# A change to a kernel

A Trainium2 kernel in raw Bass. Each change is traced through the code before it is run; then its result is given, and at the end why.

## The kernel

This version passes the check below. Parts that the changes do not touch are left out, as marked.

~~~python
import concourse.bass as bass
from concourse import mybir
from contextlib import ExitStack
def build(nc, B, T, HID, H, F, NE, TOPK,
          x, x_t, wq_t, wkv_t, wo_t, rope_cos, rope_sin, gate_w, expert_bias, w_all,
          c_expert, c_token, c_tile, c_tri, out):
    f32, f32r, bf16, i32 = mybir.dt.float32, mybir.dt.float32r, mybir.dt.bfloat16, mybir.dt.int32
    ALU, ACT, AX = mybir.AluOpType, mybir.ActivationFunctionType, mybir.AxisListType
    ds = bass.ds
    P, PLOG = 128, 7
    N = B * T
    D = HID // H
    KC = HID // P
    HG = P // D
    NG = H // HG
    CH = 512
    NCH = N // CH
    QT = T // P
# ... lines 19 to 21 left out
    FP = F // KC
    W3, W2, WW = KC * F, 2 * KC * F, 2 * KC * F + KC * HID
    SCALE = float(D) ** -0.5
# ... lines 25 to 28 left out
    VW = 2 * D + 1
    SR = 3 * D
    assert NSPLIT * SPLIT == (NE + 1) * WW
    def dram(name, shape, dt):
        return nc.dram_tensor(name, shape, dt).ap()
    q_dram = dram("q_dram", (2, NG, HG, D, N), f32)
    k_dram = dram("k_dram", (SR + 1, N), f32)
    v_dram = dram("v_dram", (P, NT, VW), f32)
# ... lines 37 to 43 left out
    def sem(stack, name):
        return stack.enter_context(nc.semaphore(name))
    def sb(stack, name, shape, dt=f32):
        return stack.enter_context(nc.sbuf_tensor(name, shape, dt))
    def wait_alone(eng, s, value):
        eng.wait_ge(s, value)
        eng.sem_inc(s_passed, 1)
    s_passed = sem(top, "s_passed")
    psum = top.enter_context(nc.psum_tensor("psum", [P, 8, 512], f32))
    ident = sb(top, "ident", [P, P])
    identb = sb(top, "identb", [P, P], bf16)
    mask_q = sb(top, "mask_q", [P, P], bf16)
    mask_k = sb(top, "mask_k", [P, HG, P], bf16)
    logits = sb(top, "logits", [P, NT, NE])
    pos = sb(top, "pos", [P, TOPK, NT], i32)
    def projections():
        with ExitStack() as st:
            xt = sb(st, "xt", [P, 2, KC, CH])
            xh = sb(st, "xh", [P, 2, KC, CH], f32r)
            xl = sb(st, "xl", [P, 2, KC, CH], f32r)
# ... lines 64 to 66 left out
            wq = sb(st, "wq", [P, KC, H, 2, D // 2])
            cos = sb(st, "cos", [P, H, D // 2])
            sin = sb(st, "sin", [P, H, D // 2])
            t1 = sb(st, "t1", [P, 2, H, D // 2])
            kst = sb(st, "kst", [SR + 1, 2, CH], f32r)
            vt = sb(st, "vt", [P, CH])
            vst = sb(st, "vst", [P, 2, CH // P, VW], f32r)
            qhi = sb(st, "qhi", [P, 2, CH], f32r)
            qlo = sb(st, "qlo", [P, 2, CH], f32r)
# ... lines 76 to 88 left out
            def _(sp):
# ... lines 90 to 94 left out
                for r in range(2):
                    sp.sem_inc(s_kv[r], 32)
                    sp.sem_inc(s_q[r], 32)
                with sp.Fori(0, NCH // 2) as i:
                    for r in range(2):
                        c = 2 * i + r
                        for g in range(NG):
                            sp.wait_ge(s_ev, UN * c + UN + 2 + g)
                            for part, src in ((0, qhi), (1, qlo)):
                                dst = q_dram[part, g].rearrange("j d n -> (j d) n")
                                sp.dma_start(dst[:, ds(c * CH, CH)], src[:, g % 2, :].bitcast(f32)
                                             ).then_inc(s_q[g % 2], 16)
                        sp.wait_ge(s_ev, UN * c + UN + UN)
                        sp.dma_start(k_dram[:, ds(c * CH, CH)], kst[:, r, :].bitcast(f32)).then_inc(s_kv[r], 16)
                        sp.dma_start(v_dram[:, ds(c * (CH // P), CH // P), :],
# ... lines 110 to 114 left out
            def _(pool):
                x_cols = x_t.rearrange("(c p) n -> p c n", p=P)
                def load(c, r):
                    wait_alone(pool, s_xl, c + 1)
                    pool.dma_start(xt[:, r, :, :], x_cols[:, :, ds(c * CH, CH)]).then_inc(s_x[r], 16)
                load(0, 0)
                load(1, 1)
                pool.memset(ident[:, :], 0.0).then_inc(s_init, 1)
                pool.memset(mask_q[:, :], 0.0).then_inc(s_init, 1)
# ... lines 124 to 126 left out
                pool.affine_select(out=ident[:, :], in_=ident[:, :], compare_op=ALU.not_equal, fill=1.0,
                                   base=0, pattern=[[-1, P]], channel_multiplier=1).then_inc(s_init, 1)
                pool.affine_select(out=mask_q[:, :], in_=mask_q[:, :], compare_op=ALU.is_ge, fill=MASKED,
                                   base=0, pattern=[[-1, P]], channel_multiplier=1).then_inc(s_init, 1)
                pool.affine_select(out=mask_k[:, :, :], in_=mask_k[:, :, :], compare_op=ALU.is_ge, fill=MASKED,
                                   base=0, pattern=[[0, HG], [1, P]], channel_multiplier=-1).then_inc(s_init, 1)
                pool.wait_ge(s_init, 7)
                pool.tensor_copy(identb[:, :], ident[:, :]).then_inc(s_init, 1)
# ... lines 135 to 140 left out
            def _(pe):
                pe.wait_ge(s_rot, 1)
                pe.wait_ge(s_init, 8)
                with pe.Fori(0, NCH // 2) as i:
                    for r in range(2):
                        c = 2 * i + r
                        pe.wait_ge(s_xl, c + 3)
                        for n in range(1 + NG):
                            pe.wait_ge(s_ev, UN * c + n + 1)
                            for k in range(KC):
                                for m, (a, b) in enumerate(((wh, xh), (wl, xh), (wh, xl))):
                                    mm = nc.tensor.matmul(psum[:, n, :], a[:, k, n * P:(n + 1) * P], b[:, r, k, :],
                                                          start=(k == 0 and m == 0), stop=(k == KC - 1 and m == 2))
                            mm.then_inc(s_mm, 1)
                        wait_alone(pe, s_vt, c + 1)
                        wait_alone(pe, s_ev, UN * c + UN)
                        for j in range(CH // P):
                            mm = nc.tensor.transpose(psum[:, NG + 1, j * D:(j + 1) * D],
                                                     vt[SR:P, j * P:(j + 1) * P], ident[SR:P, SR:P])
                        mm.then_inc(s_mm, 1)
# ... lines 161 to 167 left out
            def _(dve):
                dve.sem_inc(s_ev, UN)
                dve.sem_inc(s_xl, 2)
                dve.wait_ge(s_w, 48)
                turned = w[:, :, P:].rearrange("p c (h e d) -> p c h e d", e=2, d=D // 2)
                for k in range(KC):
                    a, b = wq[:, k, :, 0, :], wq[:, k, :, 1, :]
                    for half, (first, second, op) in enumerate(((cos, sin, ALU.subtract), (sin, cos, ALU.add))):
                        n = 2 * k + half
                        if n >= 1:
                            dve.wait_ge(s_step, 3 * n)
                        nc.vector.tensor_tensor(t1[:, 0], a, first[:, :, :], ALU.mult).then_inc(s_step, 1)
                        nc.vector.tensor_tensor(t1[:, 1], b, second[:, :, :], ALU.mult).then_inc(s_step, 1)
                        dve.wait_ge(s_step, 3 * n + 2)
                        nc.vector.tensor_tensor(turned[:, k, :, half, :], t1[:, 0], t1[:, 1], op).then_inc(s_step, 1)
# ... lines 183 to 188 left out
                nc.vector.memset(kst[SR:SR + 1, :, :].bitcast(f32), 1.0).then_inc(s_k, 1)
                nc.vector.memset(vst[:, :, :, D:D + 1].bitcast(f32), 1.0).then_inc(s_k, 1)
# ... lines 191 to 195 left out
                def chunk(c, i, r, prepare):
                    dve.wait_ge(s_kv[r], 32 * i + 32)
                    dve.wait_ge(s_mm, UN * c + MM0 + 1)
                    nc.vector.tensor_copy(kst[0:SR, r, :], psum[0:SR, 0, :]).then_inc(s_k, 1)
                    nc.vector.tensor_copy(vt[SR:P, :], psum[SR:P, 0, :]).then_inc(s_vt, 1)
                    dve.wait_ge(s_k, c + 3)
                    nc.vector.tensor_tensor(kst[2 * D:SR, r, :], psum[2 * D:SR, 0, :],
                                            kst[2 * D:SR, r, :].bitcast(f32), ALU.subtract).then_inc(s_ev, 1)
# ... lines 204 to 210 left out
                    v_turned = psum[:, NG + 1, 0:CH // P * D].rearrange("p (j d) -> p j d", d=D)
                    nc.vector.tensor_copy(vst[:, r, :, 0:D], v_turned).then_inc(s_vh, 1)
                    dve.wait_ge(s_vh, c + 1)
                    nc.vector.tensor_tensor(vst[:, r, :, D + 1:VW], v_turned, vst[:, r, :, 0:D].bitcast(f32),
# ... lines 215 to 218 left out
            def _(act):
# ... lines 220 to 230 left out
                act.sem_inc(s_mm, MM0)
                round_x(0, 0, 0)
                chunks(act, chunk)
    def attention():
        NQ = 2 * QT
        steps = [(Q, s, 2 * s, min(2, Q % QT + 1 - 2 * s)) for Q in range(NQ) for s in range((Q % QT + 2) // 2)]
        NS = len(steps)
        LAG = 3
# ... lines 239 to 256 stand in the diff
            for n, (Qn, _, _, nj) in enumerate(steps):
                side, shifts = [("shift", Q) for Q in shifts], []
                work, time = work + fixed[n], time + nj
                while todo and (first[todo[0][0]] - 3 <= n or n == NS - 2 or
                                (work < rate * time and todo[0][0] <= Qn + LOOK)):
                    Q, e = todo.pop(0)
                    side.append(e)
# ... lines 264 to 279 stand in the diff
        CUTS = 4
        with ExitStack() as st:
            qs = [sb(st, f"qs{r}", [SR + 1, HG, T], f32r) for r in range(2)]
            ks = [sb(st, f"ks{r}", [SR + 1, T], f32r) for r in range(2)]
            vs = [sb(st, f"vs{r}", [P, QT, VW], f32r) for r in range(2)]
            probs = sb(st, "probs", [P, 3, 2, HG * P])
            phi = sb(st, "phi", [P, RING, 2, HG * P], f32r)
            plo = sb(st, "plo", [P, RING, 2, HG * P], f32r)
            o_t = sb(st, "o_t", [VW, 2, HG * P])
            attn = [sb(st, f"attn{r}", [P, QT, HG, D]) for r in range(2)]
            mparts = sb(st, "mparts", [P, MR, HG, T // CH])
            mfull = sb(st, "mfull", [P, MR, HG])
            mrow = sb(st, "mrow", [HG, MR, P], f32r)
            raw = sb(st, "raw", [P, SPLIT])
            whi = sb(st, "whi", [P, SPLIT], f32r)
            wlo = sb(st, "wlo", [P, SPLIT], f32r)
            rden = sb(st, "rden", [P, 2, HG, 1])
            olo = sb(st, "olo", [P, 2, HG, D])
            osum = sb(st, "osum", [P, 2, HG, D])
            s_ld = [sem(st, f"s2_ld{r}") for r in range(2)]
# ... lines 300 to 306 stand in the diff
            score_bank = lambda n: 2 + 2 * (n % 2)
            out_bank = lambda Q: 6 + Q % 2
# ... lines 309 to 314 stand in the diff
                eng.wait_ge(s, (i + (1 if n >= 0 else 0)) * len(mine) + mine.index(m) + 1)
            @block.sync
            def _(sp):
                attn_rows = attn_dram.rearrange("(t p) n -> p t n", p=P)
                def load(i, r):
                    b, g = i // (NG // 2), 2 * (i % (NG // 2)) + r
                    sp.dma_start(ks[r][:, :].bitcast(f32), k_dram[:, ds(b * T, T)]).then_inc(s_ld[r], 16)
                    for row, part in ((0, 0), (D, 1), (2 * D, 0)):
                        src = q_dram[part].rearrange("g j d n -> d g j n")[:, ds(g, 1), :, ds(b * T, T)]
# ... lines 324 to 332 stand in the diff
                    r, q = tile_of(Q)
                    sp.wait_ge(s_read, number(i, more, ("shift", Q)) + 3)
                    sp.wait_ge(s_row, 16 * ((0 if i is None else i * NQ) + Q) + 16)
                    sp.dma_start(qs[r][SR:SR + 1, :, q * P:(q + 1) * P].bitcast(f32),
                                 mrow[:, Q % MR, :].bitcast(f32)).then_inc(s_row, 16)
                def round_(i, more):
                    for kind, Q, *_ in orders[more]:
# ... lines 340 to 346 stand in the diff
                sp.sem_inc(s_at[1], 16)
                sp.sem_inc(s_row, 16)
                load(0, 0)
                load(0, 1)
                for Q in range(TA):
                    shift_row(None, True, Q)
                with sp.Fori(0, ROUNDS - 1) as i:
                    round_(i, True)
                round_(ROUNDS - 1, False)
                for r in range(2):
                    sp.wait_ge(s_at[r], 16 + 16 * ROUNDS)
# ... lines 358 to 388 stand in the diff
                    r, q = tile_of(Q)
                    if s == 0:
                        pe.wait_ge(s_row, 16 * NQ * i + 16 * Q + 32)
                    pe.wait_ge(s_ex, i * NS + n + 1)
                    for jj in range(nj):
                        j = j0 + jj
                        o = psum[:, score_bank(n) + jj, :]
                        mm = nc.tensor.matmul(o, ks[r][:, j * P:(j + 1) * P], qs[r][:, :, q * P:(q + 1) * P],
                                              start=True, stop=(j != q))
                        if j == q:
                            mm = nc.tensor.matmul(o, identb[:, :], mask_k[:, :, :], start=False, stop=True)
                    mm.then_inc(s_sc, 1)
                def values(i, n):
                    Q, s, j0, nj = steps[n]
# ... lines 403 to 409 stand in the diff
                            mm = nc.tensor.matmul(psum[0:VW, out_bank(Q), :], vs[r][:, j, :], part[:, n % RING, jj, :],
                                                  start=(j == 0 and part is phi), stop=(j == q and part is plo))
                    mm.then_inc(s_pv, 1)
                def round_(i, more):
                    after, tail = plans[more]
                    for n in range(NS):
                        scores(i, n)
                        half = len(after[n]) // 2
                        for e in after[n][:half]:
                            side(i, more, e)
                        if n >= LAG:
                            values(i, n - LAG)
                        for e in after[n][half:]:
                            side(i, more, e)
                    for n in range(NS - LAG, NS):
                        values(i, n)
                    for e in tail:
                        side(i, more, e)
                for e in prologue:
                    side(None, True, e)
                with pe.Fori(0, ROUNDS - 1) as i:
                    round_(i, True)
                round_(ROUNDS - 1, False)
            @block.scalar
# ... lines 434 to 440 stand in the diff
                    act.wait_ge(s_sc, i * NS + n + 1)
                    wait_lo(act, i, n - 3)
                    nc.scalar.activation(probs[:, n % 3, 0:nj, :], psum[:, score_bank(n):score_bank(n) + nj, :],
                                         ACT.Exp, scale=SCALE).then_inc(s_ex, 1)
                def round_probs(i, n):
                    nj = steps[n][3]
                    act.wait_ge(s_ex, i * NS + n + 3)
                    act.wait_ge(s_pv, i * NS + n + 1)
                    nc.scalar.activation(phi[:, n % RING, 0:nj, :], probs[:, n % 3, 0:nj, :], ACT.Copy
                                         ).then_inc(s_hi, 1)
# ... lines 451 to 457 stand in the diff
                        round_probs(i, n)
                        for Q in range(NQ):
                            if last_step[Q] + LAG + 1 == n:
                                copy_out(i, Q)
                    for Q in range(NQ):
# ... lines 463 to 469 left out
            def _(pool):
                pool.sem_inc(s_lop, len(by_pool))
                pool.sem_inc(s_ws, 2 * CUTS)
# ... lines 473 to 494 left out
                assert PIECES * len(stages) <= len(by_pool)
                gap = len(by_pool) // (PIECES * len(stages))
                with pool.Fori(0, ROUNDS) as i:
                    for m, n in enumerate(by_pool):
                        wait_alone(pool, s_hi, i * NS + n + 1)
                        rest_of_probs(nc.gpsimd, i, n, s_lop)
                        if m % gap == 0 and m // gap < PIECES * len(stages):
                            stages[m // gap % len(stages)](i * PIECES + m // gap // len(stages))
# ... lines 503 to 539 stand in the diff
                        rest_of_probs(nc.vector, i, n, s_lod)
                dve.sem_inc(s_read, 2)
                dve.sem_inc(s_lod, len(by_dve))
                def round_(i, more):
                    after, tail = plans[more]
                    for n in range(NS):
                        half = len(after[n]) // 2
                        for e in after[n][:half]:
                            side(i, more, e)
                        if n >= 1:
                            rest(i, n - 1)
                        for e in after[n][half:]:
                            side(i, more, e)
                    rest(i, NS - 1)
                    for e in tail:
                        side(i, more, e)
                for e in prologue:
                    side(None, True, e)
                with dve.Fori(0, ROUNDS - 1) as i:
                    round_(i, True)
                round_(ROUNDS - 1, False)
    def post_attention():
        with ExitStack() as st:
# ... lines 563 to 575 left out
            s_ld = [sem(st, f"s3_ld{r}") for r in range(2)]
# ... lines 577 to 583 left out
            def _(sp):
                sp.dma_start(wo[:, :, :], wo_t.rearrange("(c p) n -> p c n", p=P)).then_inc(s_w, 16)
                sp.dma_start(gw[:, :, :], gate_w.rearrange("(c p) n -> p c n", p=P)).then_inc(s_w, 16)
                def load(t, r):
                    sp.wait_ge(s_y, t + 1)
                    sp.dma_start(at[:, r, :], attn_dram[ds(t * P, P), :]).then_inc(s_ld[r], 16)
                    sp.dma_start(xs[:, r, :], x[ds(t * P, P), :]).then_inc(s_ld[r], 16)
                def store(t, r):
                    sp.wait_ge(s_x1, t + 1)
                    sp.dma_start(x1_dram[ds(t * P, P), :], x1[:, r, :]).then_inc(s_st[r], 16)
                sp.sem_inc(s_st[0], 16)
                sp.sem_inc(s_st[1], 16)
                load(0, 0)
                load(1, 1)
                with sp.Fori(0, NT // 2 - 1) as i:
                    for r in range(2):
                        load(2 * i + 2 + r, r)
                        store(2 * i + r, r)
                store(NT - 2, 0)
                store(NT - 1, 1)
# ... lines 604 to 606 left out
            def _(pe):
                def project(t, i, r):
                    pe.wait_ge(s_ld[r], 32 * i + 32)
                    pe.wait_ge(s_ac, t + 1)
                    for k in range(KC):
                        mm = nc.tensor.transpose(psum[:, 0, k * P:(k + 1) * P], at[:, r, k * P:(k + 1) * P], ident[:, :])
                    mm.then_inc(s_ta, 1)
                    pe.wait_ge(s_ac, t + 2)
                    pe.wait_ge(s_y, t + 2)
                    for k in range(KC):
                        mm = nc.tensor.matmul(psum[:, 1, :], att[:, r, k, :], wo[:, k, :],
                                              start=(k == 0), stop=(k == KC - 1))
                    mm.then_inc(s_pr, 1)
                def gate(t, i, r):
                    pe.wait_ge(s_x1, t + 1)
                    pe.wait_ge(s_xc, t + 1)
                    for k in range(KC):
                        mm = nc.tensor.transpose(psum[:, 2, k * P:(k + 1) * P], x1[:, r, k * P:(k + 1) * P], ident[:, :])
                    mm.then_inc(s_tx, 1)
                    pe.wait_ge(s_xc, t + 2)
                    pe.wait_ge(s_gc, t + 1)
                    for k in range(KC):
                        mm = nc.tensor.matmul(psum[:, 3, 0:NE], xt[:, r, k, :], gw[:, k, :],
                                              start=(k == 0), stop=(k == KC - 1))
                    mm.then_inc(s_g, 1)
# ... lines 632 to 642 left out
            def _(act):
# ... lines 644 to 654 left out
                act.sem_inc(s_ac, 1)
                act.sem_inc(s_xc, 1)
# ... lines 657 to 669 left out
            def _(dve):
                def norm(t, i, r):
                    dve.wait_ge(s_pr, t + 1)
                    nc.vector.tensor_tensor(y[:, r, :], psum[:, 1, :], xs[:, r, :], ALU.add).then_inc(s_y, 1)
# ... lines 674 to 678 left out
                    nc.vector.tensor_scalar(mv[:, r, 1:2], mv[:, r, 1:2], EPS, None, ALU.add).then_inc(s_var, 1)
                    dve.wait_ge(s_std, t + 1)
                    nc.vector.reciprocal(rstd[:, r:r + 1], std[:, r:r + 1]).then_inc(s_ln, 1)
                    dve.wait_ge(s_ln, 3 * t + 3)
                    dve.wait_ge(s_st[r], 16 * i + 16)
                    nc.vector.tensor_scalar(x1[:, r, :], y[:, r, :], mv[:, r, 0:1], rstd[:, r:r + 1],
                                            ALU.subtract, ALU.mult).then_inc(s_x1, 1)
# ... lines 686 to 689 left out
                dve.sem_inc(s_y, 2)
                dve.sem_inc(s_gc, 1)
# ... lines 692 to 700 left out
    def expert_tiles(st, name, n_tiles, shared, block, xin, ybuf, score_of, weights_of, s_ld, s_used, s_y, s_st,
# ... lines 702 to 709 left out
        s = {n: sem(st, f"{name}_{n}") for n in names}
        XB, UB, GB, HB, YB = 0, 1, 2, 3, 4
        out_done = s["dn"]
        @block.tensor
        def _(pe):
            def turn_x(t, i, r):
                pe.wait_ge(s_ld[r], 16 * i + 16)
                for k in range(KC):
                    mm = nc.tensor.transpose(psum[:, XB, k * P:(k + 1) * P], xin[:, r, k * P:(k + 1) * P], ident[:, :])
                mm.then_inc(s_used, 1)
            def up(t):
                w = weights_of(pe, t, True)
                pe.wait_ge(s["xlo"], t + 1)
                for bank, col in ((UB, 0), (GB, W3)):
                    for k in range(KC):
                        for n, (a, part) in enumerate(((xh, 0), (xh, 1), (xl, 0))):
                            mm = nc.tensor.matmul(psum[:, bank, 0:F], a[:, k, :], w(P, part, col + k * F, F),
                                                  start=(k == 0 and n == 0), stop=(k == KC - 1 and n == 2))
                mm.then_inc(s["up"], 1)
            def turn_h(t):
                pe.wait_ge(s["h"], t + 1)
                for k in range(KC):
                    mm = nc.tensor.transpose(psum[0:FP, HB, k * P:(k + 1) * P], h[:, k * FP:(k + 1) * FP], ident[:, :])
                mm.then_inc(s["th"], 1)
            def down(t, w):
                pe.wait_ge(s["hlo"], t + 1)
                pe.wait_ge(s_y, t + 1)
                for k in range(KC):
                    for n, (a, part) in enumerate(((hh, 0), (hh, 1), (hl, 0))):
                        mm = nc.tensor.matmul(psum[:, YB, :], a[:, k, :], w(FP, part, W2 + k * HID, HID),
                                              start=(k == 0 and n == 0), stop=(k == KC - 1 and n == 2))
                mm.then_inc(s["dn"], 1)
            pe.sem_inc(s["dn"], 1)
# ... lines 743 to 759 left out
        def _(act):
# ... lines 761 to 794 left out
        def _(dve):
            def gated(t):
                dve.wait_ge(s["silu"], t + 1)
                nc.vector.scalar_tensor_tensor(out=h[:, :], in0=psum[:, GB, 0:F], scalar=score_of(t), in1=gact[:, :],
                                               op0=ALU.mult, op1=ALU.mult).then_inc(s["h"], 1)
# ... lines 800 to 809 left out
            def add_residual(t, i, r):
# ... lines 811 to 814 left out
                nc.vector.tensor_tensor(ybuf[:, r, :], psum[:, YB, :], ybuf[:, r, :], ALU.add).then_inc(s_y, 1)
# ... lines 816 to 832 left out
    def experts():
        NK = NT * TOPK
        with ExitStack() as outer:
# ... lines 836 to 841 left out
            def routing():
                with ExitStack() as st:
# ... lines 844 to 863 left out
                    def _(sp):
# ... lines 865 to 870 left out
                    def _(act):
# ... lines 872 to 874 left out
                    def _(pe):
# ... lines 876 to 881 left out
                    def _(dve):
# ... lines 883 to 891 left out
                        then(v.reduce_max(row["mx"][:, :, 0], logits[:, :, :], axis=AX.X))
                        then(v.tensor_tensor(a["shifted"][:, :, :], logits[:, :, :],
                                             row["mx"][:, :, :].to_broadcast(TE), ALU.subtract))
                        dve.sem_inc(s_exp, 1)
                        dve.wait_ge(s_exp, 2)
                        then(v.reduce_sum(row["sum"][:, :, 0], a["expd"][:, :, :], axis=AX.X))
                        then(v.reciprocal(row["inv"][:, :, :], row["sum"][:, :, :]))
                        then(v.tensor_tensor(a["score"][:, :, :], a["expd"][:, :, :],
                                             row["inv"][:, :, :].to_broadcast(TE), ALU.mult))
                        dve.wait_ge(s_in, 80)
                        then(v.tensor_tensor(a["biased"][:, :, :], a["score"][:, :, :],
                                             ex["bias"][:, :, :].to_broadcast(TE), ALU.add))
                        entries = entry[:, :, :].rearrange("p (t k) e -> p t k e", k=TOPK)
                        for k, oh in enumerate(("oh0", "oh1")):
                            then(v.reduce_max(row["best"][:, :, 0], a["biased"][:, :, :], axis=AX.X))
                            then(v.tensor_tensor(a["eq"][:, :, :], a["biased"][:, :, :],
                                                 row["best"][:, :, :].to_broadcast(TE), ALU.is_equal))
                            then(v.scalar_tensor_tensor(out=a["cand"][:, :, :], in0=a["eq"][:, :, :],
                                                        scalar=-float(NE), in1=ex["iota"][:, :, :].to_broadcast(TE),
# ... lines 911 to 920 left out
                        dve.sem_inc(s_m, 1)
# ... lines 922 to 967 left out
            def shared_expert():
                with ExitStack() as st:
# ... lines 970 to 973 left out
                    s_ld = [sem(st, f"s5_ld{r}") for r in range(2)]
# ... lines 975 to 982 left out
                    def _(sp):
# ... lines 984 to 989 left out
                        def load(t, r):
                            sp.wait_ge(s_used, t + 1)
                            sp.dma_start(xin[:, r, :], x1_dram[ds(t * P, P), :]).then_inc(s_ld[r], 16)
# ... lines 993 to 995 left out
                        def store(t, r):
                            sp.wait_ge(s_y, t + 2)
                            sp.dma_start(y_dram[ds(t * P, P), :], ybuf[:, r, :]).then_inc(s_st[r], 16)
                        sp.sem_inc(s_st[0], 16)
                        sp.sem_inc(s_st[1], 16)
# ... lines 1001 to 1015 left out
                    def _(pool):
# ... lines 1017 to 1029 left out
                    def _(act):
                        act.sem_inc(s_used, 2)
                        act.sem_inc(s_y, 1)
                    @block.tensor
                    def _(pe):
                        pe.wait_ge(s_wl, 32)
                    expert_tiles(st, "e5", NT, True, block, xin, ybuf, lambda t: 1.0, weights_of,
                                 s_ld, s_used, s_y, s_st, residual=s_fill)
            def routed_experts():
                with ExitStack() as st:
# ... lines 1040 to 1042 left out
                    s_ld = [sem(st, f"s6_ld{r}") for r in range(2)]
# ... lines 1044 to 1053 left out
                    def _(act):
                        act.sem_inc(s_used, 2)
                        act.sem_inc(s_y, 1)
# ... lines 1057 to 1060 left out
                    def _(pool):
                        with pool.Fori(0, RT // 2) as i:
                            for r in range(2):
# ... lines 1064 to 1067 left out
                                pool.indirect_dma_start(xin[:, r, :], None, x1_dram,
                                                        bass.IndirectOffsetOnAxis(ap=idx[:, r:r + 1], axis=0)
                                                        ).then_inc(s_ld[r], 16)
                    @block.sync
                    def _(sp):
                        sp.sem_inc(s_st[0], 16)
                        sp.sem_inc(s_st[1], 16)
# ... lines 1075 to 1085 left out
                        def store(t, r):
                            sp.wait_ge(s_y, t + 2)
                            sp.dma_start(r_dram[ds(t * P, P), :], ybuf[:, r, :]).then_inc(s_st[r], 16)
# ... lines 1089 to 1102 left out
    def combine():
        with ExitStack() as st:
# ... lines 1105 to 1113 left out
            s_ld = [sem(st, f"s7_ld{r}") for r in range(2)]
# ... lines 1115 to 1120 left out
            def _(sp):
                with sp.Fori(0, NT // 2) as i:
                    for r in range(2):
                        t = 2 * i + r
                        sp.wait_ge(s_o, t + 1)
                        sp.dma_start(ys[:, r, :], y_dram[ds(t * P, P), :]).then_inc(s_ld[r], 16)
            @block.scalar
            def _(act):
                act.sem_inc(s_st[0], 16)
                act.sem_inc(s_st[1], 16)
                act.sem_inc(s_o, 2)
# ... lines 1132 to 1141 left out
            def _(pool):
# ... lines 1143 to 1154 left out
            def _(dve):
                v = nc.vector
                LN = 5
                with dve.Fori(0, NT // 2) as i:
                    for r in range(2):
                        t = 2 * i + r
                        dve.wait_ge(s_ld[r], 16 * i + 16)
                        dve.wait_ge(s_gt[r], 32 * i + 32)
                        v.tensor_tensor(g0[:, r, :], g0[:, r, :], g1[:, r, :], ALU.add).then_inc(s_ln, 1)
                        dve.wait_ge(s_ln, LN * t + 1)
                        v.tensor_tensor(ys[:, r, :], ys[:, r, :], g0[:, r, :], ALU.add).then_inc(s_ln, 1)
# ... lines 1166 to 1170 left out
                        v.tensor_scalar(mv[:, 1:2], mv[:, 1:2], EPS, None, ALU.add).then_inc(s_var, 1)
                        dve.wait_ge(s_std, t + 1)
                        v.reciprocal(rstd[:, :], std[:, :]).then_inc(s_ln, 1)
                        dve.wait_ge(s_ln, LN * t + 5)
                        dve.wait_ge(s_st[r], 16 * i + 16)
                        v.tensor_scalar(o[:, r, :], ys[:, r, :], mv[:, 0:1], rstd[:, :],
                                        ALU.subtract, ALU.mult).then_inc(s_o, 1)
# ... lines 1178 to 1183 left out
def kernel(**inputs):
# ... lines 1185 to 1190 left out
    B, T, HID = x.shape
    D = a["attn_Wk"].shape[0]
    H = HID // D
    NE, _, F = a["ffn_w1"].shape
    TOPK, P = 2, 128
# ... lines 1196 to 1198 left out
    FP = F // KC
    order = np.concatenate([np.arange(0, D, 2), np.arange(1, D, 2)])
    heads = (np.arange(H)[:, None] * D + order[None, :]).reshape(-1)
    half = D // 2
# ... lines 1203 to 1238 left out
~~~

## The check

Each version is built for the chip and then run in the instruction-level simulator with its race detector on. The run must end, and the outputs must be finite and agree with the reference within bounds. A version can fail by a data race, a semaphore race, a deadlock, NaN or inf, wrong values, a read of memory that it has not written, or a refusal by the build. The simulator fills memory that was never written with NaN and refuses most reads of bytes that still belong to an earlier tile.

## Change 1, to the kernel above

~~~diff
--- before.py
+++ after.py
@@ -239,18 +239,23 @@
         RING = 4
         last_step = {t[0]: n for n, t in enumerate(steps)}
         MR = 8
-        TA = 4
+        TA = 3
         LOOK = min(MR - 2, QT // 2)
         by_pool = [n for n in range(NS) if n % 3 == 2]
         by_dve = [n for n in range(NS) if n % 3 != 2]
+        chunk_width = lambda Q, c: min(CH, Q % QT * P + P - c * CH)
         turn_step = {Q: n + LAG + 2 for Q, n in last_step.items()}
         def max_events(Q):
-            return [("max", Q, h, c) for h in range(HG) for c in range((Q % QT * P + P + CH - 1) // CH)]
+            events = []
+            for c in range((Q % QT * P + P + CH - 1) // CH):
+                heads = min(HG, CH // chunk_width(Q, c))
+                events += [("max", Q, h, c, heads) for h in range(0, HG, heads)]
+            return events
         def plan(more):
             todo = [(Q, e) for Q in range(TA, NQ + (TA if more else 0)) for e in max_events(Q)]
             fixed = [(nj * CH if n in by_dve else 0) + 600 * (n in turn_step.values())
                      for n, (_, _, _, nj) in enumerate(steps)]
-            columns = lambda e: 60 + min(CH, e[1] % QT * P + P - e[3] * CH)
+            columns = lambda e: 60 + e[4] * chunk_width(e[1], e[3])
             rate = (sum(fixed) + sum(columns(e) for _, e in todo)) / sum(t[3] for t in steps)
             first = [n for n, t in enumerate(steps) if t[1] == 0] + [NS + n for n, t in enumerate(steps) if t[1] == 0]
             after, work, time, shifts = [], 0, 0, []
@@ -264,16 +269,17 @@
                     work += columns(e)
                     if not todo or todo[0][0] != Q:
                         shifts.append(Q)
-                side += [("turn", Q) for Q in range(NQ) if turn_step[Q] == n]
+                side = [("turn", Q) for Q in range(NQ) if turn_step[Q] == n] + side
                 after.append(side)
             return after, [("turn", Q) for Q in range(NQ) if turn_step[Q] >= NS]
         prologue = [e for Q in range(TA) for e in max_events(Q) + [("shift", Q)]]
         plans = {more: plan(more) for more in (True, False)}
         orders = {more: [e for side in after for e in side] + tail for more, (after, tail) in plans.items()}
-        A0, NA = len(prologue), len(orders[True])
-        index = {more: {e: n for n, e in enumerate(order)} for more, order in orders.items()}
+        index = {more: {e: n for n, e in enumerate(e for e in order if e[0] != "turn")}
+                 for more, order in orders.items()}
+        A0, NA = len(prologue), len(index[True])
         assert A0 % 2 == 0 and NA % 2 == 0 and NS % 3 == 0 and NS % RING == 0 and NQ % MR == 0
-        assert index[True]["turn", QT - 1] < index[True]["max", NQ, 0, 0]
+        assert orders[True].index(("turn", QT - 1)) < orders[True].index(max_events(NQ)[0])
         ROUNDS = NU // 2
         PIECES = NSPLIT // ROUNDS
         assert NSPLIT % ROUNDS == 0
@@ -300,7 +306,7 @@
             s_side, s_read = sem(st, "s2_side"), sem(st, "s2_read")
             s_sc, s_ex, s_hi = sem(st, "s2_sc"), sem(st, "s2_ex"), sem(st, "s2_hi")
             s_lod, s_lop, s_pv, s_oc = sem(st, "s2_lod"), sem(st, "s2_lop"), sem(st, "s2_pv"), sem(st, "s2_oc")
-            s_mf, s_row, s_turn = sem(st, "s2_mf"), sem(st, "s2_row"), sem(st, "s2_turn")
+            s_mf, s_row, s_trn, s_turn = sem(st, "s2_mf"), sem(st, "s2_row"), sem(st, "s2_trn"), sem(st, "s2_turn")
             s_at = [sem(st, f"s2_at{r}") for r in range(2)]
             s_wl, s_ws, s_wst = sem(st, "s2_wl"), sem(st, "s2_ws"), sem(st, "s2_wst")
             block = st.enter_context(nc.Block())
@@ -309,6 +315,8 @@
             tile_of = lambda Q: (Q % NQ // QT, Q % QT)
             def number(i, more, e):
                 return prologue.index(e) if i is None else A0 + i * NA + index[more][e]
+            def side_bank(i, more, e):
+                return (prologue.index(e) if i is None else index[more][e]) % 2
             def wait_lo(eng, i, n):
                 m = n % NS
                 mine, s = (by_dve, s_lod) if m in by_dve else (by_pool, s_lop)
@@ -324,9 +332,9 @@
                         sp.dma_start(qs[r][row:row + D, :, :].bitcast(f32), src.rearrange("d g j n -> d (g j) n")
                                      ).then_inc(s_ld[r], 16)
                     sp.dma_start(vs[r][:, :, :].bitcast(f32), v_dram[:, ds(b * QT, QT), :]).then_inc(s_ld[r], 16)
-                def store(i, more, r):
+                def store(i, r):
                     b, g = i // (NG // 2), 2 * (i % (NG // 2)) + r
-                    sp.wait_ge(s_read, number(i, more, ("turn", r * QT + QT - 1)) + 3)
+                    sp.wait_ge(s_turn, 4 * NQ * i + 4 * (r * QT + QT) + 8)
                     sp.dma_start(attn_rows[:, ds(b * QT, QT), ds(g * P, P)],
                                  attn[r][:, :, :, :].rearrange("p t j d -> p t (j d)")).then_inc(s_at[r], 16)
                 def shift_row(i, more, Q):
@@ -340,7 +348,7 @@
                         if kind == "shift":
                             shift_row(i, more, Q)
                         elif kind == "turn" and Q % QT == QT - 1:
-                            store(i, more, Q // QT)
+                            store(i, Q // QT)
                             if more:
                                 load(i + 1, Q // QT)
                 sp.sem_inc(s_at[0], 16)
@@ -358,31 +366,34 @@
             @block.tensor
             def _(pe):
                 def side(i, more, e):
-                    n = number(i, more, e)
-                    bank = (prologue.index(e) if i is None else index[more][e]) % 2
-                    Q = e[1]
+                    kind, Q = e[:2]
                     r, q = tile_of(Q)
-                    unit_round = 0 if i is None else i + Q // NQ
-                    pe.wait_ge(s_read, n + 1)
-                    if e[0] == "max":
-                        _, _, h, c = e
-                        if q == 0 and h == 0 and c == 0:
-                            pe.wait_ge(s_ld[r], 80 * unit_round + 80)
-                        w = min(CH, q * P + P - c * CH)
+                    if kind == "turn":
+                        pe.wait_ge(s_oc, i * NQ + Q + 3)
+                        for h in range(HG):
+                            mm = nc.tensor.transpose(psum[:, out_bank(Q), h * VW:(h + 1) * VW],
+                                                     o_t[:, Q % 2, h * P:(h + 1) * P], ident[0:VW, 0:VW])
+                        mm.then_inc(s_trn, 1)
+                        return
+                    bank = side_bank(i, more, e)
+                    if kind == "max":
+                        _, _, h0, c, heads = e
+                        if h0 == 0 and q == 0:
+                            pe.wait_ge(s_ld[r], 80 * (0 if i is None else i + Q // NQ) + 80)
+                        pe.wait_ge(s_read, number(i, more, e) + 1)
+                        w = chunk_width(Q, c)
                         diag = c * CH + w == q * P + P
-                        mm = nc.tensor.matmul(psum[:, bank, 0:w], qs[r][0:SR, h, q * P:(q + 1) * P],
-                                              ks[r][0:SR, c * CH:c * CH + w], start=True, stop=not diag)
-                        if diag:
-                            mm = nc.tensor.matmul(psum[:, bank, w - P:w], identb[:, :], mask_q[:, :],
-                                                  start=False, stop=True)
-                    elif e[0] == "shift":
+                        for m in range(heads):
+                            mm = nc.tensor.matmul(psum[:, bank, m * w:(m + 1) * w],
+                                                  qs[r][0:SR, h0 + m, q * P:(q + 1) * P],
+                                                  ks[r][0:SR, c * CH:c * CH + w], start=True, stop=not diag)
+                            if diag:
+                                mm = nc.tensor.matmul(psum[:, bank, (m + 1) * w - P:(m + 1) * w], identb[:, :],
+                                                      mask_q[:, :], start=False, stop=True)
+                    else:
+                        pe.wait_ge(s_read, number(i, more, e) + 1)
                         pe.wait_ge(s_mf, (0 if i is None else i * NQ) + Q + 1)
                         mm = nc.tensor.transpose(psum[0:HG, bank, 0:P], mfull[:, Q % MR, :], ident[:, :])
-                    else:
-                        pe.wait_ge(s_oc, i * NQ + Q + 3)
-                        for h in range(HG):
-                            mm = nc.tensor.transpose(psum[:, bank, h * VW:(h + 1) * VW],
-                                                     o_t[:, Q % 2, h * P:(h + 1) * P], ident[0:VW, 0:VW])
                     mm.then_inc(s_side, 1)
                 def scores(i, n):
                     Q, s, j0, nj = steps[n]
@@ -403,7 +414,7 @@
                     r, q = tile_of(Q)
                     wait_lo(pe, i, n)
                     if s == 0:
-                        pe.wait_ge(s_oc, i * NQ + Q + 1)
+                        pe.wait_ge(s_turn, 4 * NQ * i + 4 * Q + 3)
                     for jj in range(nj):
                         j = j0 + jj
                         for part in (phi, plo):
@@ -434,7 +445,7 @@
             def _(act):
                 def copy_out(i, Q):
                     act.wait_ge(s_pv, i * NS + last_step[Q] + RING + 1)
-                    act.wait_ge(s_turn, 3 * NQ * i + 3 * Q + 1)
+                    act.wait_ge(s_turn, 4 * NQ * i + 4 * Q + 1)
                     nc.scalar.activation(o_t[:, Q % 2, :], psum[0:VW, out_bank(Q), :], ACT.Copy).then_inc(s_oc, 1)
                 def exps(i, n):
                     nj = steps[n][3]
@@ -451,7 +462,7 @@
                 act.sem_inc(s_ex, 2)
                 act.sem_inc(s_pv, RING)
                 act.sem_inc(s_oc, 2)
-                act.sem_inc(s_turn, 6)
+                act.sem_inc(s_turn, 8)
                 with act.Fori(0, ROUNDS) as i:
                     for n in range(NS):
                         exps(i, n)
@@ -503,37 +514,38 @@
             @block.vector
             def _(dve):
                 def side(i, more, e):
-                    n = number(i, more, e)
-                    bank = (prologue.index(e) if i is None else index[more][e]) % 2
-                    Q = e[1]
+                    kind, Q = e[:2]
                     r, q = tile_of(Q)
+                    if kind == "turn":
+                        if q == 0:
+                            dve.wait_ge(s_at[r], 16 * i + 16)
+                        dve.wait_ge(s_trn, i * NQ + Q + 1)
+                        turned = psum[:, out_bank(Q), 0:HG * VW].rearrange("p (h v) -> p h v", v=VW)
+                        nc.vector.reciprocal(rden[:, Q % 2, :, :], turned[:, :, D:D + 1]).then_inc(s_turn, 1)
+                        nc.vector.tensor_copy(olo[:, Q % 2, :, :], turned[:, :, D + 1:VW]).then_inc(s_turn, 1)
+                        dve.wait_ge(s_turn, 4 * NQ * i + 4 * Q + 10)
+                        nc.vector.tensor_tensor(osum[:, Q % 2, :, :], turned[:, :, 0:D], olo[:, Q % 2, :, :], ALU.add
+                                                ).then_inc(s_turn, 1)
+                        dve.wait_ge(s_turn, 4 * NQ * i + 4 * Q + 11)
+                        nc.vector.tensor_tensor(attn[r][:, q, :, :], osum[:, Q % 2, :, :],
+                                                rden[:, Q % 2, :, :].to_broadcast([P, HG, D]),
+                                                ALU.mult).then_inc(s_turn, 1)
+                        return
+                    n, bank = number(i, more, e), side_bank(i, more, e)
                     dve.wait_ge(s_side, n + 1)
-                    if e[0] == "max":
-                        _, _, h, c = e
-                        w = min(CH, q * P + P - c * CH)
-                        nc.vector.reduce_max(mparts[:, Q % MR, h, c:c + 1], psum[:, bank, 0:w], axis=AX.X
+                    if kind == "max":
+                        _, _, h0, c, heads = e
+                        w = chunk_width(Q, c)
+                        nc.vector.reduce_max(mparts[:, Q % MR, h0:h0 + heads, c],
+                                             psum[:, bank, 0:heads * w].rearrange("p (h w) -> p h w", w=w), axis=AX.X
                                              ).then_inc(s_read, 1)
-                        nchunk = (q * P + P + CH - 1) // CH
-                        if h == HG - 1 and c == nchunk - 1:
+                        if e == max_events(Q)[-1]:
                             dve.wait_ge(s_read, n + 3)
-                            nc.vector.reduce_max(mfull[:, Q % MR, :], mparts[:, Q % MR, :, 0:nchunk], axis=AX.X
+                            nc.vector.reduce_max(mfull[:, Q % MR, :], mparts[:, Q % MR, :, 0:c + 1], axis=AX.X
                                                  ).then_inc(s_mf, 1)
-                    elif e[0] == "shift":
+                    else:
                         nc.vector.tensor_scalar(mrow[:, Q % MR, :], psum[0:HG, bank, 0:P], -1.0, None, ALU.mult
                                                 ).then_inc(s_read, 1)
-                    else:
-                        if q == 0:
-                            dve.wait_ge(s_at[r], 16 * i + 16)
-                        turned = psum[:, bank, 0:HG * VW].rearrange("p (h v) -> p h v", v=VW)
-                        nc.vector.reciprocal(rden[:, Q % 2, :, :], turned[:, :, D:D + 1]).then_inc(s_turn, 1)
-                        nc.vector.tensor_copy(olo[:, Q % 2, :, :], turned[:, :, D + 1:VW]).then_inc(s_turn, 1)
-                        dve.wait_ge(s_turn, 3 * NQ * i + 3 * Q + 8)
-                        nc.vector.tensor_tensor(osum[:, Q % 2, :, :], turned[:, :, 0:D], olo[:, Q % 2, :, :], ALU.add
-                                                ).then_inc(s_turn, 1)
-                        dve.wait_ge(s_turn, 3 * NQ * i + 3 * Q + 9)
-                        nc.vector.tensor_tensor(attn[r][:, q, :, :], osum[:, Q % 2, :, :],
-                                                rden[:, Q % 2, :, :].to_broadcast([P, HG, D]),
-                                                ALU.mult).then_inc(s_read, 1)
                 def rest(i, n):
                     if n in by_dve:
                         dve.wait_ge(s_hi, i * NS + n + 1)
~~~

### Trace

1. Diff, in order.
 - Planner: `TA` 4→3; `chunk_width`; `max_events` groups `heads`; new `columns`; turns go to the front of `side`; `index` omits turns; `A0`, `NA` follow.
 - New semaphore `s_trn`; new `side_bank`.
 - SP `store` waits on `s_turn` instead of `s_read`.
 - PE `side`: turns transpose into `out_bank(Q)` (banks 6, 7) and increment `s_trn`; max events fill one bank with several heads.
 - PE `values`: `s_oc` wait becomes `s_turn >= 4*NQ*i + 4*Q + 3`.
 - ACT: `copy_out` uses `4*Q + 1`; initial `s_turn` is 8.
 - DVE `side`: turns read `out_bank(Q)` and make four `s_turn` increments; grouped `reduce_max`.

2. Shapes. `vt[SR:P]` with SR = 3D is transposed into D columns, so P - SR = D, giving D = 32, HG = 4, VW = 65. A turn fills 4·65 = 260 fp32 columns, within one 512-column bank. Max events use `heads * w`: 4·128, 2·256, 1·384, 1·512, all at most 512.

3. Are the parity asserts kept? The prologue Q = 0, 1, 2 gives 1 + 2 + 4 max events plus 3 shifts, 10, even. For 16 query tiles per unit the max events number 140 per unit, 280 plus 32 shifts, even. With turns removed from `index`, consecutive side events alternate banks 0 and 1, and `s_read >= n + 1` (2 given at the start) means event n-2 was read. This closes.

4. Does each head's start flag in a shared bank harm another head? The Trainium skill's PSUM page says `first_mm` clears bits over the bank, not data. Head m finishes its matmul and its mask matmul before head m+1 starts, on disjoint columns, so no finished sum is added to later. Correct.

5. `mparts`: the last event of a Q has h0 last and c last; `s_read >= n + 3` counts its own reduce, and `0:c + 1` covers all chunks written. In earlier chunks `heads` is 1, so all four heads were written. Correct.

6. `s_turn` counts. Before turn Q of round i the value is 8 + 4(i·NQ + Q). Reciprocal and copy give +2, matching the wait at +10; the add gives +11; the multiply +12. `store` waits 4·NQ·i + 4(r·QT + QT) + 8, exactly turn r·QT + QT - 1 complete. `values` for Q needs 4Q + 3 = 8 + 4(Q-2) + 3, the last PSUM read of turn Q-2. `copy_out` needs 4Q + 1, the reciprocal of Q-2, after `s_trn`. Memory ordering on banks 6 and 7 is therefore covered.

7. The new `values` wait makes PE wait for DVE on turn Q-2, which itself needs PE's transposes. Does PE always issue turn Q-2 first? `turn_step[Q-2] = last_step[Q-2] + 5`. `values` for the first step f of Q is issued at loop step f + 3 = last_step[Q-1] + 4. If Q-1 has a single step, these are the same loop step. There PE runs `after[n][:half]`, then `values(i, n - LAG)`, then the remainder, with `half = len(after[n]) // 2`. The turn is first in the list, so it precedes only if the list has at least two entries. A list of one gives half = 0 and the turn comes after the wait.

8. Single-step tiles have q = 0 or 1, so the same-step cases are Q = 2, QT+1 and QT+2. T is not printed, but the asserts `NS % 3 == 0`, `NS % RING == 0`, `NQ % MR == 0` admit QT = 4 (NS 12) or 16 (NS 144) and reject 8 (NS 40).

9. QT = 4: last steps are 0, 1, 3, 5, 6, 7, 9, 11. Turn 5 has step 12 = NS, so it is in `tail`. `values(i, 10)`, the first step of Q = 7, runs in `range(NS - LAG, NS)` before the tail and waits for turn 5. PE stops for ever.

10. QT = 16, Q = 2, step 5, `more` True. Every max event costs 572 except 444 at q%4 == 2. DVE blocks number 90 per unit. Rate = (92160 + 18600 + 156064)/272 = 981. Work reaches 8820 against 9810 at n = 5, so two Q = 5 events join turn 0: length 3, half 1. Turn 0 precedes `values(2)`; fine. For `more` False the rate is (266824 - 3492)/272 = 968.1, budget 9681; still fine.

11. QT = 16, Q = 17, step 76: turn 15. Q = 20 starts at 78, so its events are forced out by n = 75. If they finish there, the shift stands at 76, and the list is `[turn 15, shift 20]`, half 1. At 75 under the False rate the work without all of Q20 must be tested: total with Q20 is 140308 against 142·968.1 = 137475; without its last event 139736 is still above budget, so only the force completes it, at 75. Fine.

12. QT = 16, Q = 18, step 77: turn 16 has step 72 + 5 = 77, and the first step of Q18 is 74, so `values(i, 74)` is also at 77. Work through n = 77 with Q3..Q20 taken: max 78032 - 3492 + 3492 + 2288 + 2860 = 83180; DVE blocks 96·512 = 49152; 17 turns 10200; total 142532.
 - True: budget 146·981 = 143222, so Q21 events are popped and the list has length 3. Passes.
 - False: budget 146·968.13 = 141347, below 142532. Q21 is not forced, since 81 - 3 = 78 > 77. At 76 work is 141932 against 139411, so nothing was popped there and no shift is due at 77. The list is `[("turn", 16)]`, half 0.

13. In the final `round_(ROUNDS - 1, False)`, PE at n = 77 issues `values(i, 74)`, waiting for `s_turn` at 4·NQ·i + 75. The initial 8 plus complete turns through 15 give 4·NQ·i + 72; the other three need turn 16 on DVE, which waits for `s_trn`, incremented by PE transposes queued after that wait. No other engine increments them.

14. Remaining places: `s_at` and `s_ld` counts are unchanged, and loading after `store` follows turn QT-1, after all its scores and values. Nothing else found.

15. Weighing: PSUM ordering is sound, but the PE order of turn Q-2 and `values` of Q depends on list length. For QT = 16 the last round cycles; for QT = 4 the first round does. This is independent of schedule, so a hang is forecast.

Verdict before the run: it deadlocks (chance of passing: 9 in 100).

### Result

The version deadlocked.

~~~text
DeadlockException: Deadlock detected!
simulate(): machine quiescent with 33 timeline(s) still parked — deadlock:
  core 0 I-11974: parked on SemWait { wait: SyncWait { sync_type: semaphore, id: 134, ant_name: Some("s2_trn"), wait_mode: sem_ge_imm, wait_value: Some(241), wait_reg: None }, receive_overhead_ns: 7 }
  core 0 I-1313: parked on SemWait { wait: SyncWait { sync_type: semaphore, id: 124, ant_name: Some("s2_read"), wait_mode: sem_ge_imm, wait_value: Some(2370), wait_reg: None }, receive_overhead_ns: 0 }
  core 0 I-6167: parked on SemWait { wait: SyncWait { sync_type: semaphore, id: 135, ant_name: Some("s2_turn"), wait_mode: sem_ge_imm, wait_value: Some(971), wait_reg: None }, receive_overhead_ns: 29 }
[cut]
~~~

## Trying a fix

Steps 7, 12 and 13 found it. With NQ = 32, `s2_turn` 971 is PE's `values` wait for i = 7, Q = 18, and `s2_trn` 241 is DVE's for turn 16. `s2_read` 2370 is SP's wait for shift 21, behind them. PE's first half must hold the turn.

~~~diff
--- before.py
+++ after.py
@@ -426,5 +426,5 @@
                     for n in range(NS):
                         scores(i, n)
-                        half = len(after[n]) // 2
+                        half = max(1, len(after[n]) // 2)
                         for e in after[n][:half]:
                             side(i, more, e)
~~~

At most one turn falls on a step and it heads its list, so PE now issues it before `values`. Only one-entry lists change, and event order and counts stay. DVE may still run `rest(i, n - 1)` first; that needs scores through n - 1 and values through n - 5, both already issued. A lone max or shift also moves forward, but its `s_read` and `s_mf` producers lie earlier. A race in the unfinished last round or later phases is the remaining risk. Chance of passing: 88 in 100.

The patched version passed the check.

The run confirms that listing the turn before `values` on PE ends the deadlock, and that no race or wrong value shows behind it; the patched version was not run on a chip. The patch cures the fault. Apart from the turn, it gives up only the position of a lone max or shift, which now precedes `values`. Building the first half from the turn plus half of the other events should also do, by the same order of turn and `values`.

## Why change 1 failed

The deciding rule comes from the code: one engine's waits run in program order, so PE must queue the transposes of turn Q-2 before it waits for that turn's DVE result. Before the change `values` waited for `s_oc`, an ACT copy, and turns used the side banks, so a turn could follow it. A chip would hang too; the Trainium skill's hang page names unsatisfiable semaphore waits as a cause.

The trace in hindsight. The forecast was right; steps 7, 12 and 13 decided it.

Step 10 is false in "Every max event costs 572 except 444 at q%4 == 2": at q = 6, 10 and 14 only the last chunk's four events cost 444 and the rest 572. Its sum 156064 already counts this correctly.

The three counts of the message together fit QT = 16, which step 8 left open. Steps 9 and 15 are false for QT = 4. There turn 3 has step 5 + 5 = 10, while `first[8] - 3` is 9, so the first max event of Q = 8 is listed by n = 9. The printed `assert orders[True].index(("turn", QT - 1)) < orders[True].index(max_events(NQ)[0])` then fails, and that size is refused before any round runs. Step 8 weighs only its three named asserts, which also admit QT = 12 (NS 84).

To carry over. When a wait on one engine is made to depend on another engine's work that itself needs instructions of the first, check that the first engine queues those instructions before the wait at every step, including plan lists of a single entry and the last round's separate plan.
